# Deeper software pipeline for the gated product in the expert FFN loop: buffers, transposes, second layer, stores and scatters

A Trainium2 kernel in raw Bass, reviewed for correctness before it was run.

## The reference

~~~python
import numpy as np
import jax
import jax.numpy as jnp
def _softmax(x, axis=-1):
    return jax.nn.softmax(x, axis=axis)
def _gelu(x):
    return jax.nn.gelu(x, approximate=True)
def _silu(x):
    return jax.nn.silu(x)
def _sigmoid(x):
    return jax.nn.sigmoid(x)
def _layernorm(x, axis=-1, eps=1e-05):
    m = jnp.mean(x, axis=axis, keepdims=True)
    v = jnp.var(x, axis=axis, keepdims=True)
    return (x - m) / jnp.sqrt(v + eps)
def _scatter_add(tgt, idx, src, axis=0):
    return tgt.at[idx].add(src)
def _segment_sum(src, seg, n):
    return jax.ops.segment_sum(src, seg, n)
kernel_name = 'mk_adaln_ffn_d1_seqx_r2_c25687'
def setup_inputs(seed: int=0):
    np.random.seed(seed)
    _w = jnp.asarray
    def _rec_inputs():
        import jax
        import jax.numpy as jnp
        _rk = jax.random.key(seed)
        x = 8.748e-05 + 1 * jax.random.normal(jax.random.fold_in(_rk, 1), (4, 1024, 1024), jnp.float32)
        _lenS = 1024 - jax.random.randint(jax.random.fold_in(_rk, 7), (4,), 0, max(1, 1024 // 4) + 1, jnp.int32)
        _lenS2 = 1024 - jax.random.randint(jax.random.fold_in(_rk, 8), (4,), 0, max(1, 1024 // 4) + 1, jnp.int32)
        fside_BxSx1_0 = -0.00499425 + 1.0058 * jax.random.normal(jax.random.fold_in(_rk, 11), (4, 1024, 1), jnp.float32)
        cond_2048 = 0.00513981 + 1.0024 * jax.random.normal(jax.random.fold_in(_rk, 12), (4, 1024), jnp.float32)
        return (x, fside_BxSx1_0, cond_2048)
    x, fside_BxSx1_0, cond_2048 = _rec_inputs()
    def _L0_cond_setup():
        import jax, jax.numpy as jnp
        import numpy as np
        G, N, K = (16, 1024, 10240)
        key = jax.random.key(seed)
        k1, k2, k3 = jax.random.split(key, 3)
        return {'emb_s': jax.random.normal(k1, (G, N, 1), dtype=jnp.float32), 'emb_t': jax.random.normal(k2, (G, 1, N), dtype=jnp.float32), 'attention_weights': jax.random.normal(k3, (G, N, N), dtype=jnp.float32), 'k': K}
    _L0_cond_all = _L0_cond_setup()
    _L0_cond_in = {k: v for k, v in _L0_cond_all.items() if k in ()}
    del _L0_cond_all
    def _L0_ffn_setup():
        import jax, jax.numpy as jnp
        import numpy as np
        B, S, H = (4, 1024, 1024)
        E = 8
        F = H // E
        TOPK = 2
        LORA_R = 16
        LORA_SCALE = 1.0
        key = jax.random.key(seed)
        ks = jax.random.split(key, 7)
        x = jax.random.normal(ks[0], (B, S, H), dtype=jnp.float32)
        G = jax.random.normal(ks[1], (H, E), dtype=jnp.float32)
        gate_w = jax.random.normal(ks[2], (E, F, H), dtype=jnp.float32) * np.float32(np.sqrt(2.0 / H))
        up_w = jax.random.normal(ks[3], (E, F, H), dtype=jnp.float32) * np.float32(np.sqrt(2.0 / H))
        down_w = jax.random.normal(ks[4], (E, H, F), dtype=jnp.float32) * np.float32(np.sqrt(2.0 / F))
        lora_A = jax.random.normal(ks[5], (E, LORA_R, H), dtype=jnp.float32) * np.float32(np.sqrt(2.0 / H))
        lora_B = jax.random.normal(ks[6], (E, H, LORA_R), dtype=jnp.float32) * np.float32(np.sqrt(2.0 / LORA_R))
        return {'x': x, 'G': G, 'gate_w': gate_w, 'up_w': up_w, 'down_w': down_w, 'lora_A': lora_A, 'lora_B': lora_B}
    _L0_ffn_all = _L0_ffn_setup()
    _L0_ffn_in = {k: v for k, v in _L0_ffn_all.items() if k in ('G', 'gate_w', 'up_w', 'down_w', 'lora_A', 'lora_B')}
    del _L0_ffn_all
    return {'x': x, 'fside_BxSx1_0': fside_BxSx1_0, 'cond_2048': cond_2048, 'L0_ffn_G': _L0_ffn_in['G'], 'L0_ffn_gate_w': _L0_ffn_in['gate_w'], 'L0_ffn_up_w': _L0_ffn_in['up_w'], 'L0_ffn_down_w': _L0_ffn_in['down_w'], 'L0_ffn_lora_A': _L0_ffn_in['lora_A'], 'L0_ffn_lora_B': _L0_ffn_in['lora_B']}
def reference(x, fside_BxSx1_0, cond_2048, L0_ffn_G, L0_ffn_gate_w, L0_ffn_up_w, L0_ffn_down_w, L0_ffn_lora_A, L0_ffn_lora_B):
    import jax
    import jax.numpy as jnp
    def _L0_cond_ref(emb_s, emb_t, attention_weights, k):
        import jax, jax.numpy as jnp
        import numpy as np
        G, N, K = (16, 1024, 10240)
        g, n = (emb_s.shape[0], emb_s.shape[1])
        adj = emb_s * emb_t
        att = jax.nn.softmax(attention_weights, axis=-1) * (1.0 / np.sqrt(n).astype(np.float32))
        adj = adj * att
        diag = jnp.arange(n)
        adj = adj.at[:, diag, diag].set(-jnp.inf)
        flat = adj.reshape(g, n * n)
        _, idx = jax.lax.top_k(flat, k)
        rows = jnp.arange(g)[:, None]
        out = jnp.zeros((g, n * n), dtype=adj.dtype).at[rows, idx].set(1.0)
        return out.reshape(g, n, n)
    def _L0_ffn_ref(x, G, gate_w, up_w, down_w, lora_A, lora_B):
        import jax, jax.numpy as jnp
        import numpy as np
        B, S, H = (4, 1024, 1024)
        E = 8
        F = H // E
        TOPK = 2
        LORA_R = 16
        LORA_SCALE = 1.0
        scores = jax.nn.softmax(jnp.einsum('bsh,he->bse', x, G), axis=-1)
        value, indices = jax.lax.top_k(scores, TOPK)
        onehot = jax.nn.one_hot(indices, E, dtype=value.dtype)
        w = jnp.einsum('bsk,bske->bse', value, onehot)
        gate = jax.nn.silu(jnp.einsum('bsh,efh->bsef', x, gate_w))
        up = jnp.einsum('bsh,efh->bsef', x, up_w)
        gated = gate * up
        out = jnp.einsum('bsef,bse,ehf->bsh', gated, w, down_w)
        lr = jnp.einsum('bsh,erh->bser', x, lora_A)
        out = out + LORA_SCALE * jnp.einsum('bser,bse,ehr->bsh', lr, w, lora_B)
        return out
    x = x + _L0_ffn_ref(_L0_cond_ref(fside_BxSx1_0, cond_2048[:, None, :], x, 10240), L0_ffn_G, L0_ffn_gate_w, L0_ffn_up_w, L0_ffn_down_w, L0_ffn_lora_A, L0_ffn_lora_B)
    return x
_drawn_inputs = setup_inputs
def setup_inputs(seed=0):
    import zlib
    import numpy as np
    out = dict(_drawn_inputs(seed))
    spreads = {}
    factors = {'L0_ffn_gate_w': 2.778, 'L0_ffn_up_w': 2.766, 'L0_ffn_down_w': 2.764}
    for name, (base, spread) in spreads.items():
        noise = np.random.default_rng([zlib.crc32(name.encode()), seed]).standard_normal(out[name].shape)
        drawn = base * np.exp(spread * noise) if base else spread * noise
        out[name] = jnp.asarray(drawn.astype(out[name].dtype))
    for name, factor in factors.items():
        out[name] = (out[name] * factor).astype(out[name].dtype)
    return out
~~~

## The kernel before

This version passed the check below.

Parts that the change does not touch are left out, as marked.

~~~python
from contextlib import ExitStack
import concourse.bass as bass
from concourse import mybir
ALU = mybir.AluOpType
ACT = mybir.ActivationFunctionType
AX = mybir.AxisListType
F32 = mybir.dt.float32
F16 = mybir.dt.float16
BF16 = mybir.dt.bfloat16
I32 = mybir.dt.int32
U32 = mybir.dt.uint32
P = 128
QUAD = 32
K_TOP = 10240
DVE_COLS = 3072
GUESS = 7.17
SLOPE = 1.3 / 1.92
TINY_SQUARE = 2.0 ** -80
HALF_BIAS = float(127 * 2 ** 22 + 2 ** 22)
TWICE_BIAS = float(254 * 2 ** 23)
TO_WHOLE = 1.5 * 2.0 ** 23
RANGE = 2.0 ** 14
LIFT = 2.0 ** 4
LOWEST_BITS = -8388609
EXPONENT = 0x7F800000
SKIP = 4096.0
AIM = 28.0
BESIDE = 1.0 + 2.0 ** -21
def build(nc, x, side, cond, G, gate_w, up_w, down_w, lora_A, lora_B, out):
    B, S, H = x.shape
    E, F, _ = gate_w.shape
    R = lora_A.shape[1]
    C = S // P
    HT = H // P
    ROLES = 2
    Q = C * ROLES
    PARTS = 3
    VALS = 5
    NV = C * S
    ACT_COLS = NV - DVE_COLS
    COUNTS = 3
    DVE_CUTS = tuple(range(0, DVE_COLS + 1, S))
    ACT_CUTS = tuple(range(DVE_COLS, NV + 1, ACT_COLS // 4))
    DP, AP = len(DVE_CUTS) - 1, len(ACT_CUTS) - 1
    DVE_COUNTS = COUNTS * DP + 3
    ACT_COUNTS = COUNTS * AP
    SUMS = COUNTS + 3
    NEAR = 4
    BELOW_ORDER = (3, 0, 4, 1, 5, 2, 6, 7)
    OWN = DVE_COLS // S
    T = S * ROLES // P + E - 1
    N1 = 2 * F + R
    NG = F + R
    UP_AT, L_AT = F, 2 * F
    L_HI = F + R
    G_AT = L_HI + 2 * R
    NP = G_AT + F + R
    HALF = H // 2
    NX, NY = 3, 2
    PIECES, NC = 2 * C, 2
    assert F == P and E * R == P and E == 8 and C == 8 and B == 4
    SCALE_AT = {(0, 0): 0, (0, 1): 1, (0, 2): 2, (1, 0): 3, (1, 1): 4, (1, 2): 5, (2, 0): 6, (2, 1): 7}
    SIDE_SUM_AT = (1, 3)
    DIAG_AT = 3
    AIM_AT = {(2, 2): 1, (5, 1): 2, (8, 0): 3, (10, 1): 4}
    DVE_COUNT_AT = {(3, 1): (1, 0), (3, 2): (1, 1), (4, 0): (1, 2), (5, 2): (2, 0), (6, 0): (2, 1),
                    (6, 1): (2, 2), (8, 0): (3, 0), (8, 1): (3, 1), (8, 2): (3, 2)}
    ACT_COUNT_AT = {(3, 1): (1, 0), (3, 2): (1, 1), (3, 3): (1, 2), (4, 1): (1, 3), (5, 3): (2, 0),
                    (6, 1): (2, 1), (6, 2): (2, 2), (6, 3): (2, 3), (8, 2): (3, 0), (8, 3): (3, 1),
                    (9, 1): (3, 2), (9, 2): (3, 3)}
    SUM_AT = {(5, 0): 1, (7, 2): 2, (10, 0): 3}
    BELOW_AT = {10: (0, 2), 11: (4,), 12: (6, 7)}
    DVE_BELOW_AT = {(10, 1): 1, (11, 1): 3, (12, 1): 5}
    BEST_AT = {(10, 2): 0, (11, 0): 1, (11, 2): 2, (12, 0): 3, (12, 2): 4, (13, 0): 5, (13, 1): 6, (13, 2): 7}
    NEAREST_AT, NEAREST_SPREAD_AT = (14, 1), (14, 3)
    RANK_AT = {(15, 0): (0, 1), (15, 1): (2, 3)}
    PICK_AT, PICK_SUM_AT = (15, 2), (16, 0)
    MASK_AT = {(16, 1): (0, 1), (16, 2): (2, 3), (17, 0): (4, 5), (17, 1): (6, 7)}
    MASK_SUM_AT = (18, 1)
    CHECK_AT = (18, 2)
    TURN_AT = {(18, 3): 0, (19, 0): 1, (19, 3): 2, (20, 0): 3, (20, 3): 4, (21, 0): 5, (21, 3): 6, (22, 0): 7}
    STORE_MT_AT = {(18, 3): 0, (19, 0): 1, (19, 3): 2, (20, 0): 3, (20, 3): 4, (21, 0): 5, (21, 3): 6, (22, 0): 7}
    MAX_AT = {(19, 2): 0, (20, 0): 1, (20, 1): 2, (20, 2): 3, (21, 0): 4, (21, 2): 5, (22, 0): 6, (22, 2): 7}
    PIECE_AT = {**{j + 1: j for j in range(9)}, **{j + 4: j for j in range(9, PIECES)}}
    PIECES_FIRST = 14
    with ExitStack() as ctx:
        def sb(name, shape, dt):
            return ctx.enter_context(nc.sbuf_tensor(name, shape, dt))
        def ps(name, shape, dt=F32):
            return ctx.enter_context(nc.psum_tensor(name, shape, dt))
        def sem(name):
            return ctx.enter_context(nc.semaphore(name))
        w1 = sb("w1", [P, E, HT, 2, N1], F16)
        wd = sb("wd", [P, E, 2, H], F16)
        lb = sb("lb", [P, E, H], F16)
        v = sb("v", [P, C, S], F32)
        mask = sb("mask", [P, NV], F16)
        t_row = sb("t_row", [P, S], F32)
        xg = sb("xg", [P, NX, H], F16)
        xt = sb("xt", [P, 2, HT, P], F16)
        s_act = sb("s_act", [P, 2, NG], F32)
        g_full = sb("g_full", [P, 2, NG], F32)
        g_parts = sb("g_parts", [P, 2, NP], F16)
        gt = sb("gt", [P, 2, 3, P], F16)
        y = sb("y", [P, NY, H], F32)
        piece = sb("piece", [P, NC, 3, HALF], F32)
        gr_parts = sb("gr_parts", [P, HT, PARTS, E], BF16)
        ident = sb("ident", [P, P], F16)
        ones = sb("ones", [P, P], F32)
        minus_half = sb("minus_half", [P, P], F32)
        ones16 = sb("ones16", [P, P], F16)
        before = sb("before", [P, P], F16)
        slot_no = sb("slot_no", [P, P], F16)
        where = sb("where", [P, 2, 5, T], F32)
        small = sb("small", [P, 352], F32)
        v_flat = v[:, :, :].rearrange("p c s -> p (c s)")
        mt = t_row[:, :].bitcast(F16).rearrange("p (i t k) -> p i t k", i=2, t=HT)
        w1_raw = w1[:, :, :, :, :].rearrange("p e t q n -> p e (t q n)")
        raw_gate = [w1_raw[:, e, 0:2 * H].bitcast(F32) for e in range(E)]
        raw_up = [w1_raw[:, e, 2 * H:4 * H].bitcast(F32) for e in range(E)]
        raw_down = [wd[:, e, :, :].rearrange("p q h -> p (q h)").bitcast(F32) for e in range(E)]
        spare = piece[:, :, :, :].rearrange("p i k h -> p (i k h)")
        raw_A = spare[:, 0:H]
        flat_B = spare[:, H:2 * H]
        raw_B = flat_B.rearrange("p (e j r) -> p e j r", e=E, j=HT)
        ident32 = spare[:, 2 * H:2 * H + P]
        g_raw = spare[:, 2 * H + P:2 * H + P + HT * E].rearrange("p (a e) -> p a e", a=HT)
        g_rest = spare[:, 2 * H + 2 * P:2 * H + 2 * P + HT * E].rearrange("p (a e) -> p a e", a=HT)
        slot_int = spare[:, 2 * H + 3 * P:2 * H + 4 * P]
        unused = xt[:, 0, :, :].rearrange("p t k -> p (t k)").bitcast(BF16)
        parts_B = y[:, :, :].rearrange("p i h -> p (i h)").bitcast(F16)
        B_COLS = 3 * R
        parts_of_B = parts_B[:, 0:E * HT * B_COLS].rearrange("p (g n) -> p g n", n=B_COLS)
        norm_rows = g_full[:, :, :].rearrange("p i n -> p (i n)")[:, 0:2 * P].rearrange("p (k n) -> p k n", k=2)
        pairs_of = lambda c: mask[:, c * S:(c + 2) * S].bitcast(F32)
        places_below = (t_row[:, :], pairs_of(0), pairs_of(OWN))
        below = [places_below[i] for i in (0, 1, 0, 1, 2, 1, 0, 2)]
        diagonals = mask[:, 2 * S:3 * S].bitcast(F32).rearrange("p (j n) -> p j n", j=NEAR)
        unread = [mask[:, j * NEAR * P:(j + 1) * NEAR * P] for j in range(NEAR)]
        eq_slot = mask[:, 0:Q * P].rearrange("p (q k) -> p q k", q=Q)
        at = Q * P
        eq_tile = mask[:, at:at + Q * T].rearrange("p (q j) -> p q j", q=Q)
        at += Q * T
        table = mask[:, at:at + Q * T * VALS].rearrange("p (q j n) -> p q j n", q=Q, j=T)
        at += Q * T * VALS
        vals = mask[:, at:at + Q * VALS].rearrange("p (c r n) -> p c r n", c=C, r=ROLES)
        at += Q * VALS
        chosen = mask[:, at:at + Q * E].rearrange("p (c r e) -> p c r e", c=C, r=ROLES)
        at += Q * E
        both = mask[:, at:at + (C + 1) * E].rearrange("p (c e) -> p c e", c=C + 1)
        at += (C + 1) * E
        at += at % 2
        free = [at]
        def temp(n, dt=F32):
            free[0] += 2 * n
# ... lines 156 to 196 left out
        put_row = [table_of(n, 1, I32) for n in range(B)]
        g_scale = [table_of(n, 2) for n in range(B)]
        y_scale = [table_of(n, 3) for n in range(B)]
        expert = [table_of(n, 4, I32) for n in range(B)]
# ... lines 201 to 205 left out
        whole = lambda b: b[:, :, :].rearrange("p a b -> p (a b)").rearrange("p (t k) -> p t k", t=HT)
        blocks = lambda b: b.bitcast(F16).rearrange("p (t k) -> p t k", t=HT)
        blocks_of = lambda b: b[:, :, :].rearrange("p a b -> p (a b)").bitcast(F16).rearrange(
            "p (e j k) -> p e j k", e=2, j=HT)
        l1 = [pa[:, i, 0:N1] for i in range(2)]
        xt_ps = blocks(pb[:, 0, :])
        gt_ps = blocks(pb[:, 1, :])[:, 0:3, :]
        mt_ps = blocks(pd[:, :])
        spread_ps = pd[:, 0:NEAR * P]
# ... lines 215 to 220 left out
        mask_rows = [nc.dram_tensor(f"mask_rows{i}", [S, H], F16, kind="Internal").ap() for i in range(2)]
        put_rows = [nc.dram_tensor(f"put_rows{i}", [ROLES * S, H], F32, kind="Internal").ap() for i in range(2)]
# ... lines 223 to 253 left out
        xt_turned, xt_ready, l1_done, silu_done = (
            sem(n) for n in ("xt_turned", "xt_ready", "l1_done", "silu_done"))
        g_ready, gt_turned, gt_ready, y_done, y_ready = (
            sem(n) for n in ("g_ready", "gt_turned", "gt_ready", "y_done", "y_ready"))
        x_rows = x.rearrange("b (p c) h -> b p c h", c=C)
        out_rows = out.rearrange("b (p c) h -> b p c h", c=C)
# ... lines 260 to 271 left out
        def _(sp):
# ... lines 273 to 297 left out
            def load_piece(n, j):
                u = PIECES * n + j
                at, c, half = u % NC, j // 2, j % 2
                cols = slice(half * HALF, (half + 1) * HALF)
                if u >= NC:
                    sp.wait_ge(piece_stored[at], 16 * (u // NC))
                sp.dma_start(piece[:, at, 0, :], x_rows[n][:, c, cols]).then_inc(piece_landed[at], 16)
                for r in range(ROLES):
                    sp.dma_start(piece[:, at, 1 + r, :],
                                 put_roles[n % 2][r][:, c, cols]).then_inc(piece_landed[at], 16)
            def store_piece(n, j):
                u = PIECES * n + j
# ... lines 310 to 359 left out
        def _(pool):
            nc.gpsimd.memset(ones[:, :], 1.0)
            nc.gpsimd.memset(ones16[:, :], 1.0)
            nc.gpsimd.memset(ident[:, :], 0.0)
            nc.gpsimd.memset(ident32, 0.0)
            nc.gpsimd.memset(before[:, :], 1.0)
# ... lines 366 to 371 left out
            pool.drain()
            for eye in (ident[:, :], ident32):
                nc.gpsimd.affine_select(out=eye, in_=eye, compare_op=ALU.not_equal, fill=1.0, base=0,
                                        pattern=[[-1, P]], channel_multiplier=1)
# ... lines 376 to 408 left out
            for k in range(PARTS):
                nc.gpsimd.tensor_copy(gr_parts[:, :, k, :], rest_of)
                pool.drain()
                if k < PARTS - 1:
                    nc.gpsimd.tensor_tensor(g_rest, rest_of, gr_parts[:, :, k, :], ALU.subtract)
                    pool.drain()
                    rest_of = g_rest
# ... lines 416 to 423 left out
            nc.gpsimd.tensor_tensor(parts_of_B[:, :, 2 * R:3 * R], flat_B.rearrange("p (g r) -> p g r", r=R),
                                    parts_of_B[:, :, 0:R], ALU.subtract)
            pool.drain()
            pool.sem_inc(b_cut, 1)
            def gather(n, i):
# ... lines 429 to 431 left out
                pool.indirect_dma_start(
                    out=xg[:, g % NX, :], out_offset=None, in_=mask_rows[n % 2],
                    in_offset=bass.IndirectOffsetOnAxis(ap=mask_row[n][:, i:i + 1], axis=0),
                    bounds_check=S - 1, oob_is_err=False).then_inc(gathered[g % NX], 16)
            def put_out(n, i):
                g = tile(n, i)
                pool.wait_ge(y_ready, 2 * (g + 1))
# ... lines 439 to 442 left out
            def sum_piece(n, j):
                u = PIECES * n + j
                at = u % NC
                pool.wait_ge(piece_landed[at], 48 * (u // NC + 1))
                nc.gpsimd.tensor_tensor(piece[:, at, 0, :], piece[:, at, 0, :], piece[:, at, 1, :],
                                        ALU.add).then_inc(half_summed, 1)
                pool.wait_ge(half_summed, u + 1)
                nc.gpsimd.tensor_tensor(piece[:, at, 0, :], piece[:, at, 0, :], piece[:, at, 2, :],
                                        ALU.add).then_inc(summed_piece, 1)
            for n in range(B):
                pool.wait_ge(routed, n + 1)
                pool.wait_ge(mask_stored, 16 * (n + 1))
                for i in range(NX):
                    gather(n, i)
                if n >= 2:
                    pool.wait_ge(summed_piece, PIECES * (n - 1))
                for i in range(T):
                    if i == DIAG_AT and n + 1 < B:
                        diagonal(n + 1)
                    if i + NX < T:
                        gather(n, i + NX)
                    if i >= 3:
                        put_out(n, i - 3)
                    if n + 1 < B and i in BELOW_AT:
                        for q in BELOW_AT[i]:
                            below_third(n + 1, q)
                    if n > 0 and i in PIECE_AT:
                        sum_piece(n - 1, PIECE_AT[i])
                for i in range(T - 3, T):
                    put_out(n, i)
        @block.tensor
        def _(pe):
            pe.wait_ge(consts_ready, 1)
            def sum_one(n, k, at):
                pe.wait_ge(dve_counted, DVE_COUNTS * n + at)
                pe.matmul(total, ones[:, :], one_cnt, start=True, stop=True).then_inc(summed, 1)
            def sum_side(n):
                sum_one(n, 0, 1)
            def sum_count(n, k):
                pe.wait_ge(dve_counted, DVE_COUNTS * n + 1 + DP * k)
                pe.matmul(totals[:, 0:DP], ones[:, :], dve_cnt, start=True, stop=True)
                pe.wait_ge(act_counted, ACT_COUNTS * n + AP * k)
                pe.matmul(totals[:, DP:DP + AP], minus_half[:, :], act_cnt, start=True, stop=True).then_inc(summed, 1)
            def sum_pick(n):
                sum_one(n, COUNTS + 1, 1 + DP * COUNTS + 1)
            def sum_mask(n):
                sum_one(n, COUNTS + 2, 1 + DP * COUNTS + 2)
            def spread_nearest(n):
                pe.wait_ge(nearest_ready, n + 1)
                pe.matmul(spread_ps, ones[:, :], diagonals.rearrange("p j n -> p (j n)"),
                          start=True, stop=True).then_inc(nearest_spread, 1)
            def spread_norms():
                pe.wait_ge(norms_ready, 1)
                pe.matmul(pd[:, 0:2 * P], ones[:, :], norm_rows.rearrange("p k n -> p (k n)"),
                          start=True, stop=True).then_inc(norms_spread, 1)
            def turn_expert(e):
                pe.wait_ge(w_landed[e], 48)
                for i, (raw, bank) in enumerate(((raw_gate[e], pa), (raw_up[e], pb), (raw_down[e], pc))):
                    if e > 0:
                        pe.wait_ge(lo_cut, 3 * (e - 1) + i + 1)
                    for t in range(HT):
                        last = pe.transpose(whole(bank)[:, t, :], raw[:, t * P:(t + 1) * P], ident32)
                    last.then_inc(w_turned, 1)
            def turn_lora():
                pe.wait_ge(lo_cut, 3 * E - 2)
                pe.wait_ge(a_landed, 16)
                for t in range(HT):
                    last = pe.transpose(whole(pa)[:, t, :], raw_A[:, t * P:(t + 1) * P], ident32)
                last.then_inc(a_turned, 1)
                pe.wait_ge(b_cut, 1)
                for k in range(E // 2):
# ... lines 514 to 520 left out
                    for q in range(2 * HT):
                        at = (2 * HT * k + q) * B_COLS
                        last = pe.transpose(bank[:, q // HT, q % HT, :], parts_B[:, at:at + P], ident[:, :])
                    last.then_inc(b_turned, 1)
            def turn_mask(n, c):
                pe.wait_ge(mask_ready, n + 1)
                if n > 0 or c > 0:
                    pe.wait_ge(mt_ready, C * n + c)
                for t in range(HT):
                    last = pe.transpose(mt_ps[:, t, :], mask[:, c * S + t * P:c * S + (t + 1) * P],
                                        ident[:, :])
                last.then_inc(mask_turned, 1)
            def score(n, c):
                pe.wait_ge(mt_ready, C * n + c + 1)
                for t in range(HT):
                    last = pe.matmul(pm[:, c * PARTS * E:(c + 1) * PARTS * E], mt[:, c % 2, t, :],
                                     gr_parts[:, t, :, :].rearrange("p k e -> p (k e)"),
                                     start=(t == 0), stop=(t == HT - 1))
                if c == C - 1:
                    last.then_inc(scores_ready, 1)
            def rank(n):
                pe.wait_ge(chosen_ready, n + 1)
                flat = both.rearrange("p c e -> p (c e)")
                pe.matmul(ranks.rearrange("p c e -> p (c e)"), before[:, :], flat, start=True, stop=False)
                for c in range(C):
                    last = pe.matmul(ranks[:, c + 1:C + 1, :], ones16[:, :],
                                     both[:, c:c + 1, :].to_broadcast([P, C - c, E]),
                                     start=False, stop=(c == C - 1))
                last.then_inc(ranked, 1)
            def place_slots(n):
                pe.wait_ge(table_ready, n + 1)
                for q in range(Q):
                    last = pe.matmul(slots_ps.rearrange("p j n -> p (j n)"), eq_slot[:, q, :],
                                     table[:, q, :, :].rearrange("p j n -> p (j n)"),
                                     start=(q == 0), stop=(q == Q - 1))
                last.then_inc(slots_ready, 1)
            def turn_x(n, i):
                g = tile(n, i)
# ... lines 559 to 561 left out
                for t in range(HT):
                    last = pe.transpose(xt_ps[:, t, :], xg[:, g % NX, t * P:(t + 1) * P], ident[:, :])
                last.then_inc(xt_turned, 1)
            def load_expert(n, i):
                return pe.value_load(expert[n][0:1, i:i + 1], min_val=0, max_val=E - 1)
            def first_layer(n, i, e):
                g = tile(n, i)
                pe.wait_ge(xt_ready, g + 1)
                if g >= 2:
                    pe.wait_ge(g_ready, g - 1)
                for t in range(HT):
                    for k in range(2):
                        last = pe.matmul(l1[g % 2], xt[:, g % 2, t, :],
                                         w1[:, bass.ds(e, 1), t, k, :].rearrange("p o n -> p (o n)"),
                                         start=(t == 0 and k == 0), stop=(t == HT - 1 and k == 1))
                last.then_inc(l1_done, 1)
            def turn_g(n, i):
                g = tile(n, i)
                pe.wait_ge(g_ready, g + 1)
                if g > 0:
                    pe.wait_ge(gt_ready, g)
                for k, at in enumerate((G_AT, 0, F)):
                    last = pe.transpose(gt_ps[:, k, :], g_parts[:, g % 2, at:at + P], ident[:, :])
                last.then_inc(gt_turned, 1)
            def second_layer(n, i, e):
                g = tile(n, i)
                pe.wait_ge(gt_ready, g + 1)
                for half in range(2):
                    cols = slice(half * HALF, (half + 1) * HALF)
                    if g > 0:
                        pe.wait_ge(y_ready, 2 * (g - 1) + half + 1)
                    high, low, lora = (gt[:, g % 2, k, :] for k in range(3))
                    own = lambda w: w.rearrange("p o h -> p (o h)")
                    pe.matmul(pc[:, half, :], high, own(wd[:, bass.ds(e, 1), 0, cols]), start=True, stop=False)
                    pe.matmul(pc[:, half, :], high, own(wd[:, bass.ds(e, 1), 1, cols]), start=False, stop=False)
                    pe.matmul(pc[:, half, :], low, own(wd[:, bass.ds(e, 1), 0, cols]), start=False, stop=False)
                    pe.matmul(pc[:, half, :], lora, own(lb[:, bass.ds(e, 1), cols]),
                              start=False, stop=True).then_inc(y_done, 1)
            turn_expert(0)
            sum_side(0)
            for k in range(1, COUNTS + 1):
                sum_count(0, k)
            spread_nearest(0)
# ... lines 605 to 621 left out
            for n in range(B):
                pe.wait_ge(routed, n + 1)
                turn_x(n, 0)
                turn_x(n, 1)
                experts = {}
                more = n + 1 < B
                def between(i, spot):
# ... lines 629 to 632 left out
                    if (i, spot) in SUM_AT:
                        sum_count(n + 1, SUM_AT[i, spot])
                    if (i, spot) == NEAREST_SPREAD_AT:
                        spread_nearest(n + 1)
                    if (i, spot) == PICK_SUM_AT:
                        sum_pick(n + 1)
                    if (i, spot) == MASK_SUM_AT:
                        sum_mask(n + 1)
                    if (i, spot) in TURN_AT:
                        c = TURN_AT[i, spot]
                        turn_mask(n + 1, c)
                        if c > 0:
                            score(n + 1, c - 1)
                for i in range(T):
                    experts[i] = load_expert(n, i)
                    first_layer(n, i, experts[i])
                    between(i, 0)
                    if i + 2 < T:
                        turn_x(n, i + 2)
                    between(i, 1)
                    if i >= 1:
                        turn_g(n, i - 1)
                    between(i, 2)
                    if i >= 2:
                        second_layer(n, i - 2, experts[i - 2])
                    between(i, 3)
                if more:
                    score(n + 1, C - 1)
                turn_g(n, T - 1)
                second_layer(n, T - 2, experts[T - 2])
                if more:
                    rank(n + 1)
                second_layer(n, T - 1, experts[T - 1])
                if more:
                    place_slots(n + 1)
        @block.scalar
        def _(act):
            def exponential(n, c):
                act.wait_ge(max_ready, C * n + c + 1)
                nc.scalar.activation(v[:, c, :], v[:, c, :], ACT.Exp, bias=neg_max[:, c:c + 1],
                                     accum_out=row_sum[:, c:c + 1]).then_inc(exp_done, 1)
            def count(n, k, p):
                if p == 0:
                    if k == 1:
                        act.wait_ge(diag_done, n + 1)
                    act.wait_ge(threshold_ready, COUNTS * n + k)
                cols = slice(ACT_CUTS[p], ACT_CUTS[p + 1])
                nc.scalar.activation(mask[:, cols], v_flat[:, cols], ACT.Sign, bias=t_at[k - 1], scale=-1.0,
                                     accum_out=act_cnt[:, p:p + 1]).then_inc(act_counted, 1)
# ... lines 682 to 715 left out
            def silu(n, i):
                g = tile(n, i)
                act.wait_ge(l1_done, g + 1)
                nc.scalar.activation(s_act[:, g % 2, 0:F], l1[g % 2][:, 0:F], ACT.Silu,
                                     scale=d1).then_inc(silu_done, 1)
            def store_y(n, i, half):
                g = tile(n, i)
                act.wait_ge(y_done, 2 * g + half + 1)
# ... lines 724 to 760 left out
            for k in range(1, E // 2):
                store_lora(k)
            for c in range(C):
                exponential(1, c)
            for n in range(B):
                more = n + 1 < B
                def between(i, spot):
                    if more and (i, spot) in ACT_COUNT_AT:
                        k, p = ACT_COUNT_AT[i, spot]
                        count(n + 1, k, p)
                    if more and (i, spot) in STORE_MT_AT:
                        store_mt(n + 1, STORE_MT_AT[i, spot])
                store_xt(n, 0)
                store_xt(n, 1)
                for i in range(T):
                    silu(n, i)
                    between(i, 0)
                    if i + 2 < T:
                        store_xt(n, i + 2)
                    between(i, 1)
                    if i >= 2:
                        store_y(n, i - 2, 0)
                    between(i, 2)
                    if i >= 2:
                        store_y(n, i - 2, 1)
                    between(i, 3)
                store_y(n, T - 2, 0)
                store_y(n, T - 2, 1)
                if more:
                    probabilities(n + 1)
                store_y(n, T - 1, 0)
                store_y(n, T - 1, 1)
                if n + 2 < B:
                    for c in range(C):
                        exponential(n + 2, c)
        @block.vector
        def _(dve):
            V = nc.vector
            def maximum(n, c):
                dve.wait_ge(x_landed[c], 16 * (n + 1))
                V.tensor_reduce(neg_max[:, c:c + 1], v[:, c, :], AX.X, ALU.max,
                                negate=True).then_inc(max_ready, 1)
            def side_sum(n):
                dve.wait_ge(side_landed, 16 * (n + 1))
                dve.wait_ge(t_landed, 16 * (n + 1))
                V.tensor_reduce(one_cnt, side_t, AX.X, ALU.add,
                                apply_absolute_value=True).then_inc(dve_counted, 1)
# ... lines 808 to 820 left out
            LACK = P * ACT_COLS / 2 - float(K_TOP)
            def aim(n, k):
# ... lines 823 to 841 left out
                elif k == 3:
                    V.tensor_scalar(miss_2, raw_miss, LACK, None, ALU.add)
                    V.tensor_scalar(miss_aim, raw_miss, LACK + AIM, None, ALU.add)
                    V.tensor_tensor(t_step, t_at[1], t_at[0], ALU.subtract)
                    dve.drain()
                    V.tensor_tensor(miss_step, miss_1, miss_2, ALU.subtract)
                    V.tensor_tensor(reach, t_step, miss_aim, ALU.mult)
                    dve.drain()
# ... lines 850 to 879 left out
            def nearest_below(n):
                dve.drain()
                V.max(nearest, best)
                dve.drain()
                V.tensor_tensor(diagonals, ident[:, :].unsqueeze(1).to_broadcast([P, NEAR, P]),
                                nearest[:, 0:NEAR].unsqueeze(2).to_broadcast([P, NEAR, P]),
                                ALU.mult).then_inc(nearest_ready, 1)
# ... lines 887 to 925 left out
            def general_mask(n):
# ... lines 927 to 972 left out
                dve.drain()
                V.tensor_tensor(tab[:, 0:P], tab[:, P:2 * P], ident[:, :], ALU.mult)
                dve.drain()
                V.tensor_reduce(quota, tab[:, 0:P], AX.X, ALU.add)
                dve.drain()
                V.tensor_tensor(quota, eq_cnt, quota, ALU.subtract)
                dve.drain()
                V.tensor_tensor(quota, quota, gt_all, ALU.subtract)
                dve.drain()
                V.tensor_scalar(quota, quota, float(K_TOP), None, ALU.add)
# ... lines 983 to 1004 left out
            def cut_low(e):
                for i, (bank, high, low) in enumerate((
# ... lines 1007 to 1011 left out
                    V.scalar_tensor_tensor(low, whole(bank), s2 if i == 2 else s1, high, ALU.mult,
                                           ALU.subtract).then_inc(lo_cut, 1)
            def cut_lora_low():
                dve.wait_ge(a_high, 1)
                V.scalar_tensor_tensor(xt[:, 1, :, :], whole(pa), s1, xt[:, 0, :, :], ALU.mult,
                                       ALU.subtract).then_inc(a_low, 1)
                dve.drain()
                V.tensor_copy(w1[:, :, :, 1, L_AT:L_AT + R],
                              xt[:, 1, :, :].rearrange("p t (e r) -> p e t r", e=E)).then_inc(lora_ready, 1)
            def largest_norms():
# ... lines 1022 to 1024 left out
                dve.drain()
                V.tensor_tensor(norm_rows, ident[:, :].unsqueeze(1).to_broadcast([P, 2, P]),
                                norms.unsqueeze(2).to_broadcast([P, 2, P]), ALU.mult).then_inc(norms_ready, 1)
            def make_scales():
# ... lines 1029 to 1052 left out
            def choose(n):
# ... lines 1054 to 1063 left out
                V.tensor_tensor(logits, logits, top8[:, :, 0:1].to_broadcast([P, C, E]),
                                ALU.subtract).then_inc(logits_ready, 1)
                number = expert_no.unsqueeze(1).to_broadcast([P, C, E])
                for r in range(ROLES):
# ... lines 1068 to 1073 left out
            def weigh(n):
# ... lines 1075 to 1093 left out
                for k in range(PARTS):
                    V.tensor_copy(vals[:, :, :, 1 + k], pair)
                    if k < PARTS - 1:
                        dve.drain()
                        V.tensor_tensor(pair, pair, vals[:, :, :, 1 + k], ALU.subtract)
                        dve.drain()
                for r in range(ROLES):
# ... lines 1101 to 1143 left out
                dve.drain()
                V.tensor_scalar(expert[n], expert_f, float(E - 1), None, ALU.min)
            def take_slots(n):
                dve.wait_ge(slots_ready, n + 1)
                pair = slots_ps[:, :, 0]
                V.tensor_scalar(none_here, pair, 0.0, SKIP, ALU.is_equal, ALU.mult)
                V.tensor_scalar(second_here, pair, float(S), -float(S), ALU.is_gt, ALU.mult)
                V.tensor_reduce(y_scale[n], slots_ps[:, :, 1:1 + PARTS], AX.X, ALU.add)
                V.tensor_scalar(g_scale[n], slots_ps[:, :, 4], one_scale, None, ALU.mult)
                dve.drain()
                V.tensor_scalar(y_scale[n], y_scale[n], y_unscale, None, ALU.mult)
                V.scalar_tensor_tensor(none_here, none_here, -1.0, pair, ALU.add, ALU.add)
                dve.drain()
                V.tensor_copy(put_row[n], none_here)
                V.tensor_tensor(mask_row[n], none_here, second_here, ALU.add)
                dve.drain()
                dve.sem_inc(routed, 1)
            def gate(n, i):
                g = tile(n, i)
                dve.wait_ge(silu_done, g + 1)
                if g >= 2:
                    dve.wait_ge(gt_turned, g - 1)
                V.scalar_tensor_tensor(g_full[:, g % 2, :], l1[g % 2][:, F:N1], g_scale[n][:, i:i + 1],
                                       s_act[:, g % 2, :], ALU.mult, ALU.mult)
                V.scalar_tensor_tensor(g_parts[:, g % 2, G_AT:NP], l1[g % 2][:, F:N1],
                                       g_scale[n][:, i:i + 1], s_act[:, g % 2, :], ALU.mult, ALU.mult)
                V.tensor_scalar(g_parts[:, g % 2, L_HI:G_AT].rearrange("p (k r) -> p k r", k=2),
                                l1[g % 2][:, L_AT:N1].unsqueeze(1).to_broadcast([P, 2, R]),
                                g_scale[n][:, i:i + 1], None, ALU.mult)
                dve.drain()
                V.tensor_tensor(g_parts[:, g % 2, 0:F + R], g_full[:, g % 2, :],
                                g_parts[:, g % 2, G_AT:NP], ALU.subtract).then_inc(g_ready, 1)
            def store_gt(n, i):
                g = tile(n, i)
                dve.wait_ge(gt_turned, g + 1)
                if g >= 2:
                    dve.wait_ge(y_done, 2 * (g - 1))
                V.tensor_copy(gt[:, g % 2, :, :], gt_ps).then_inc(gt_ready, 1)
            def route(n):
                choose(n)
                weigh(n)
                place_pairs(n)
                fill_table(n)
                take_slots(n)
            for c in range(C):
                maximum(0, c)
            side_sum(0)
            for c in range(C):
                scale_rows(0, c)
            for k in range(1, COUNTS + 1):
                aim(0, k)
                for p in range(DP):
# ... lines 1196 to 1218 left out
            for n in range(B):
# ... lines 1220 to 1233 left out
                    if here in DVE_BELOW_AT:
                        below_third(n + 1, DVE_BELOW_AT[here])
                    if here in BEST_AT:
                        take_best(n + 1, BEST_AT[here])
                    if here == NEAREST_AT:
                        nearest_below(n + 1)
                    if here in RANK_AT:
                        rank_nearest(n + 1, RANK_AT[here])
                    if here == PICK_AT:
                        pick(n + 1)
                    if here in MASK_AT:
                        make_mask(n + 1, MASK_AT[here])
                    if here == CHECK_AT:
                        check_mask(n + 1)
                    if n + 2 < B and here in MAX_AT:
                        maximum(n + 2, MAX_AT[here])
                for i in range(T):
                    between(i, 0)
                    gate(n, i)
                    between(i, 1)
                    if i >= 1:
                        store_gt(n, i - 1)
                    between(i, 2)
                store_gt(n, T - 1)
                if more:
                    route(n + 1)
            for c in range(C):
                dve.wait_ge(last_x_landed[c], 16)
                dve.wait_ge(rows_landed[c], 32)
                for r in range(ROLES):
                    last = V.tensor_tensor(v[:, c, :], v[:, c, :], last_put[c][r], ALU.add)
                    if r + 1 < ROLES:
                        dve.drain()
                last.then_inc(last_summed, 1)
_INS = ['x', 'fside_BxSx1_0', 'cond_2048', 'L0_ffn_G', 'L0_ffn_gate_w', 'L0_ffn_up_w',
        'L0_ffn_down_w', 'L0_ffn_lora_A', 'L0_ffn_lora_B']
_OUTS = [((4, 1024, 1024), 'float32')]
def kernel(**inputs):
    import numpy as _np
    import concourse.bacc as _bacc
    from concourse import mybir as _mybir
    from concourse.bass_utils import run_bass_kernel_spmd as _run
    nc = _bacc.Bacc("TRN2", target_bir_lowering=False, num_devices=1)
    arrays, args = {}, []
    for name in _INS:
        a = _np.ascontiguousarray(inputs[name])
        arrays[f"in_{name}_dram"] = a
        args.append(nc.dram_tensor(f"in_{name}_dram", a.shape, _mybir.dt.from_np(a.dtype),
                                   kind="ExternalInput").ap())
    for i, (shape, dtype) in enumerate(_OUTS):
        dt = _mybir.dt.from_np(_np.dtype(dtype))
        args.append(nc.dram_tensor(f"out_{i}_dram", shape, dt, kind="ExternalOutput").ap())
# ... lines 1286 to 1289 left out
~~~

## The change

The change gives the tensor engine one more tile of slack between the gating done on the vector engine and the transpose of its result. `turn_g`, `store_gt`, `second_layer`, `store_y` and `put_out` each run one tile later. `g_parts` therefore gets three slots (`NG_PARTS`). To pay for the third slot in a nearly full SBUF, `g_full` shrinks to one slot and the start-up scratch `norm_rows` moves onto `g_parts`.

~~~diff
--- before.py
+++ after.py
@@ -55,8 +55,9 @@
     L_HI = F + R
     G_AT = L_HI + 2 * R
     NP = G_AT + F + R
     HALF = H // 2
+    NG_PARTS = 3
     NX, NY = 3, 2
     PIECES, NC = 2 * C, 2
     assert F == P and E * R == P and E == 8 and C == 8 and B == 4
     SCALE_AT = {(0, 0): 0, (0, 1): 1, (0, 2): 2, (1, 0): 3, (1, 1): 4, (1, 2): 5, (2, 0): 6, (2, 1): 7}
@@ -98,10 +99,10 @@
         t_row = sb("t_row", [P, S], F32)
         xg = sb("xg", [P, NX, H], F16)
         xt = sb("xt", [P, 2, HT, P], F16)
         s_act = sb("s_act", [P, 2, NG], F32)
-        g_full = sb("g_full", [P, 2, NG], F32)
-        g_parts = sb("g_parts", [P, 2, NP], F16)
+        g_full = sb("g_full", [P, NG], F32)
+        g_parts = sb("g_parts", [P, NG_PARTS, NP], F16)
         gt = sb("gt", [P, 2, 3, P], F16)
         y = sb("y", [P, NY, H], F32)
         piece = sb("piece", [P, NC, 3, HALF], F32)
         gr_parts = sb("gr_parts", [P, HT, PARTS, E], BF16)
@@ -130,9 +131,9 @@
         unused = xt[:, 0, :, :].rearrange("p t k -> p (t k)").bitcast(BF16)
         parts_B = y[:, :, :].rearrange("p i h -> p (i h)").bitcast(F16)
         B_COLS = 3 * R
         parts_of_B = parts_B[:, 0:E * HT * B_COLS].rearrange("p (g n) -> p g n", n=B_COLS)
-        norm_rows = g_full[:, :, :].rearrange("p i n -> p (i n)")[:, 0:2 * P].rearrange("p (k n) -> p k n", k=2)
+        norm_rows = g_parts[:, :, :].rearrange("p i n -> p (i n)").bitcast(F32)[:, 0:2 * P].rearrange("p (k n) -> p k n", k=2)
         pairs_of = lambda c: mask[:, c * S:(c + 2) * S].bitcast(F32)
         places_below = (t_row[:, :], pairs_of(0), pairs_of(OWN))
         below = [places_below[i] for i in (0, 1, 0, 1, 2, 1, 0, 2)]
         diagonals = mask[:, 2 * S:3 * S].bitcast(F32).rearrange("p (j n) -> p j n", j=NEAR)
@@ -460,16 +461,16 @@
                     if i == DIAG_AT and n + 1 < B:
                         diagonal(n + 1)
                     if i + NX < T:
                         gather(n, i + NX)
-                    if i >= 3:
-                        put_out(n, i - 3)
+                    if i >= 4:
+                        put_out(n, i - 4)
                     if n + 1 < B and i in BELOW_AT:
                         for q in BELOW_AT[i]:
                             below_third(n + 1, q)
                     if n > 0 and i in PIECE_AT:
                         sum_piece(n - 1, PIECE_AT[i])
-                for i in range(T - 3, T):
+                for i in range(T - 4, T):
                     put_out(n, i)
         @block.tensor
         def _(pe):
             pe.wait_ge(consts_ready, 1)
@@ -580,9 +581,9 @@
                 pe.wait_ge(g_ready, g + 1)
                 if g > 0:
                     pe.wait_ge(gt_ready, g)
                 for k, at in enumerate((G_AT, 0, F)):
-                    last = pe.transpose(gt_ps[:, k, :], g_parts[:, g % 2, at:at + P], ident[:, :])
+                    last = pe.transpose(gt_ps[:, k, :], g_parts[:, g % NG_PARTS, at:at + P], ident[:, :])
                 last.then_inc(gt_turned, 1)
             def second_layer(n, i, e):
                 g = tile(n, i)
                 pe.wait_ge(gt_ready, g + 1)
@@ -649,16 +650,18 @@
                     between(i, 0)
                     if i + 2 < T:
                         turn_x(n, i + 2)
                     between(i, 1)
-                    if i >= 1:
-                        turn_g(n, i - 1)
+                    if i >= 2:
+                        turn_g(n, i - 2)
                     between(i, 2)
-                    if i >= 2:
-                        second_layer(n, i - 2, experts[i - 2])
+                    if i >= 3:
+                        second_layer(n, i - 3, experts[i - 3])
                     between(i, 3)
                 if more:
                     score(n + 1, C - 1)
+                turn_g(n, T - 2)
+                second_layer(n, T - 3, experts[T - 3])
                 turn_g(n, T - 1)
                 second_layer(n, T - 2, experts[T - 2])
                 if more:
                     rank(n + 1)
@@ -777,14 +780,16 @@
                     between(i, 0)
                     if i + 2 < T:
                         store_xt(n, i + 2)
                     between(i, 1)
-                    if i >= 2:
-                        store_y(n, i - 2, 0)
+                    if i >= 3:
+                        store_y(n, i - 3, 0)
                     between(i, 2)
-                    if i >= 2:
-                        store_y(n, i - 2, 1)
+                    if i >= 3:
+                        store_y(n, i - 3, 1)
                     between(i, 3)
+                store_y(n, T - 3, 0)
+                store_y(n, T - 3, 1)
                 store_y(n, T - 2, 0)
                 store_y(n, T - 2, 1)
                 if more:
                     probabilities(n + 1)
@@ -1160,20 +1165,20 @@
                 dve.sem_inc(routed, 1)
             def gate(n, i):
                 g = tile(n, i)
                 dve.wait_ge(silu_done, g + 1)
-                if g >= 2:
-                    dve.wait_ge(gt_turned, g - 1)
-                V.scalar_tensor_tensor(g_full[:, g % 2, :], l1[g % 2][:, F:N1], g_scale[n][:, i:i + 1],
+                if g >= NG_PARTS:
+                    dve.wait_ge(gt_turned, g - NG_PARTS + 1)
+                V.scalar_tensor_tensor(g_full[:, :], l1[g % 2][:, F:N1], g_scale[n][:, i:i + 1],
                                        s_act[:, g % 2, :], ALU.mult, ALU.mult)
-                V.scalar_tensor_tensor(g_parts[:, g % 2, G_AT:NP], l1[g % 2][:, F:N1],
+                V.scalar_tensor_tensor(g_parts[:, g % NG_PARTS, G_AT:NP], l1[g % 2][:, F:N1],
                                        g_scale[n][:, i:i + 1], s_act[:, g % 2, :], ALU.mult, ALU.mult)
-                V.tensor_scalar(g_parts[:, g % 2, L_HI:G_AT].rearrange("p (k r) -> p k r", k=2),
+                V.tensor_scalar(g_parts[:, g % NG_PARTS, L_HI:G_AT].rearrange("p (k r) -> p k r", k=2),
                                 l1[g % 2][:, L_AT:N1].unsqueeze(1).to_broadcast([P, 2, R]),
                                 g_scale[n][:, i:i + 1], None, ALU.mult)
                 dve.drain()
-                V.tensor_tensor(g_parts[:, g % 2, 0:F + R], g_full[:, g % 2, :],
-                                g_parts[:, g % 2, G_AT:NP], ALU.subtract).then_inc(g_ready, 1)
+                V.tensor_tensor(g_parts[:, g % NG_PARTS, 0:F + R], g_full[:, :],
+                                g_parts[:, g % NG_PARTS, G_AT:NP], ALU.subtract).then_inc(g_ready, 1)
             def store_gt(n, i):
                 g = tile(n, i)
                 dve.wait_ge(gt_turned, g + 1)
                 if g >= 2:
@@ -1250,11 +1255,12 @@
                 for i in range(T):
                     between(i, 0)
                     gate(n, i)
                     between(i, 1)
-                    if i >= 1:
-                        store_gt(n, i - 1)
+                    if i >= 2:
+                        store_gt(n, i - 2)
                     between(i, 2)
+                store_gt(n, T - 2)
                 store_gt(n, T - 1)
                 if more:
                     route(n + 1)
             for c in range(C):
~~~

## The check

The check is the build for the chip, then a run in the instruction-level simulator with its race detector on. The run must end, and the outputs must be finite and agree with the reference within bounds. The ways it can end:

A. it passes
B. a data race: two accesses to the same memory (SBUF, PSUM or DRAM) that nothing orders, a PSUM bank conflict among them
C. a semaphore race: a wait that different increments can meet, or an increment or clear that is not ordered with a wait and can change what the wait sees
D. deadlock or hang: instructions wait on each other for ever, whether the build finds the cycle, the simulator stops, or the run times out
E. NaN or inf turns up in an output or on the way
F. wrong values: finite, but they differ from the reference by more than the check allows
G. a read of memory that was never written or still holds another tile's data, or an access out of bounds
H. the build refuses the kernel: no space, an operand or instruction that the hardware rules do not allow, or a check of the builder such as low-precision accumulation
I. the chip stops the program with an error

## The review, before the run

T = 1024·2/128 + 7 = 23 tiles per batch entry, and g counts tiles over all four entries.

**`g_full`, now one slot (least trusted).** Only the vector engine touches it. In `gate(g)` a `scalar_tensor_tensor` writes it, `dve.drain()` follows, and the closing `tensor_tensor` reads it.
- The read is after the drain. Two successive writes have that drain between them.
- The open pair is `gate(g)`'s closing read against `gate(g+1)`'s first write. No drain stands there, and no semaphore covers it. `silu_done` for g+1 leads back only to `g_ready` of g-1, and `gt_turned` reaches only g-2.
- Only the in-order vector queue orders this pair. A later instruction's writes cannot overtake an earlier one's reads, so the values are safe. The Trainium skill's VectorE page warns of same-engine read-after-write, which is the opposite direction.
- The remaining risk is a detector that also wants a fence for write-after-read on one engine.

**`g_parts`, three slots.** `gate(g)` waits `gt_turned >= g - NG_PARTS + 1`, so tile g-3 has been transposed, and tile g-3 is the last user of slot g % 3. PE runs `turn_g(g-3)` in its trip i-1, before anything that needs `gate(g)`. All index sites use `g % NG_PARTS`. The transposes read columns 176:304, 0:128 and 128:256, and the gate's writes to 0:144, 144:176 and 176:320 cover them.

**`norm_rows` on `g_parts`.** 3·320 fp16 is 480 fp32 and 256 are needed. PE reads it before `norms_spread`, which the scale computation should wait for long before `gate(0)`. That wait is in omitted lines, but the old alias on `g_full` needed the same order.

**`gt` and its PSUM bank.** `turn_g(g)` waits `gt_ready >= g`, so the previous copy has left bank `pb[:, 1]`. `store_gt(g)` waits `y_done >= 2(g-1)`, so `second_layer(g-2)` has finished with the slot.

**`l1` and `s_act`.** `first_layer(g)` still waits `g_ready >= g-1`, so `gate(g-2)` is done. `silu` follows `l1_done`. Two slots still suffice.

**`pc`, `y` and the scatter.** `second_layer`, `store_y` and `put_out` all move by one tile, so their mutual distances are unchanged. `store_y(g-3)` needs `put_out(g-5)`, which Pool issues one trip earlier.

**Deadlock, steady state.** `turn_g(i-2)` needs `gate(i-2)`, which `first_layer(i)` has already waited for. It also needs `store_gt(i-3)`, done in DVE trip i-1. `store_gt(i-2)` needs `turn_g(i-2)` in the same trip and `second_layer(i-4)` in PE trip i-1. The `between` hooks keep their positions relative to these calls.

**Deadlock, tail.**
- PE runs `turn_g(21)`, `second_layer(20)`, `turn_g(22)`, `second_layer(21)`, `rank`, `second_layer(22)`.
- DVE runs `store_gt(21)`, which needs `second_layer(19)` from the loop. Then comes `store_gt(22)`, which needs `second_layer(20)`, issued before `turn_g(22)`. Then `route`.
- ACT runs `store_y` for 20 and 21, `probabilities`, then 22. Pool puts 19 to 22.
- Every wait points at work already issued, and each tile appears exactly once per stage (loop plus tail gives 23).

**Semaphores.** `gt_turned` is raised only by PE, in order. Totals per entry do not change, so later entries' thresholds hold.

**Space.** `g_full` plus `g_parts` goes from 1152 + 1280 to 576 + 1920 bytes, 64 more. The visible SBUF tensors sum to about 212,700 bytes, against about 208 KiB usable. Keeping two `g_full` slots would not have fitted.

**Numerics.** The same operations run on the same operands, so nothing should move. Expert registers live one trip longer, four at once.

Chances: A 0.73, B 0.17, C 0.01, D 0.04, E 0.005, F 0.015, G 0.005, H 0.02, I 0.005.

Forecast: A

## The result

The version failed with a data race.

~~~text
RaceCondition: Single-core race (core 0)
WRITE(g_full) without proper synchronization with prior op READ(g_full) which is DVE instruction #211, but this WRITE is only synchronized with DVE instructions through #210.
Prior Instruction I-21405 : DVE TensorTensor out=[dt.float16@g_parts_set:[[960, 128], [1, 144]]] in=[dt.float32@g_full_set:[[144, 128], [1, 144]], dt.float16@g_parts_set+176:[[960, 128], [1, 144]]] op=AluOpType.subtract  update:S[g_ready]++1
Current Instruction I-21410 : DVE TensorScalarPtr wait:S[silu_done]>=2 out=[dt.float32@g_full_set:[[144, 128], [1, 144]]] in=[dt.float32@pa_set+640:[[1024, 128], [1, 144]], dt.float32@where_set+47:[[230, 128], [1, 1]], dt.float32@s_act_set+144:[[288, 128], [1, 144]]] op0=AluOpType.mult reverse0=False op1=AluOpType.mult reverse1=False apply_transpose=False is_tensor_scalar_addr=False is_scalar_tensor_tensor=True is_tensor_tensor_scan=False negate_second_output=False 
~~~

## The repair

A later version passed the same check. Against the failing version:

~~~diff
--- before.py
+++ after.py
@@ -1159,18 +1159,20 @@
                 V.tensor_scalar(y_scale[n], y_scale[n], y_unscale, None, ALU.mult)
                 V.scalar_tensor_tensor(none_here, none_here, -1.0, pair, ALU.add, ALU.add)
                 dve.drain()
                 V.tensor_copy(put_row[n], none_here)
                 V.tensor_tensor(mask_row[n], none_here, second_here, ALU.add)
                 dve.drain()
                 dve.sem_inc(routed, 1)
             def gate(n, i):
                 g = tile(n, i)
+                if g > 0:
+                    dve.wait_ge(g_ready, g)
                 dve.wait_ge(silu_done, g + 1)
                 if g >= NG_PARTS:
                     dve.wait_ge(gt_turned, g - NG_PARTS + 1)
                 V.scalar_tensor_tensor(g_full[:, :], l1[g % 2][:, F:N1], g_scale[n][:, i:i + 1],
                                        s_act[:, g % 2, :], ALU.mult, ALU.mult)
                 V.scalar_tensor_tensor(g_parts[:, g % NG_PARTS, G_AT:NP], l1[g % 2][:, F:N1],
                                        g_scale[n][:, i:i + 1], s_act[:, g % 2, :], ALU.mult, ALU.mult)
                 V.tensor_scalar(g_parts[:, g % NG_PARTS, L_HI:G_AT].rearrange("p (k r) -> p k r", k=2),
                                 l1[g % 2][:, L_AT:N1].unsqueeze(1).to_broadcast([P, 2, R]),
~~~

## Why

**The pair.** The message names a write and an earlier read of `g_full`, both on the vector engine.

- The read is DVE instruction #211, the `TensorTensor` that writes `g_parts_set` from its start and raises `g_ready`. That is the last statement of `gate`, on slot 0 of `g_parts`.
- The write carries `wait:S[silu_done]>=2`. `gate` waits `silu_done >= g + 1`, so this is tile g = 1. Its operands `pa_set+640` and `s_act_set+144` agree: both are slot 1.
- Slot 0 before tile 1 is tile 0. The pair is therefore the closing `tensor_tensor` of `gate(0, 0)` and the first `scalar_tensor_tensor` of `gate(0, 1)`.

**Why they meet.** The change makes `g_full` one slot: `g_full = sb("g_full", [P, NG], F32)`. Every tile now writes the same 144 columns that the tile before it read last.

**Why nothing orders them.** `gate(0, 0)` runs three writes, a `dve.drain()`, and then the closing read. The drain covers what stands before it, which fits the message's "only synchronized with DVE instructions through #210". The read, #211, comes after it. The fences printed in front of the next write are these:

- `dve.wait_ge(silu_done, g + 1)` leads through `silu(1)` and `l1_done` to `first_layer(1)`. That waits on `g_ready` only `if g >= 2`, and then only for `g - 1`, which is tile g-2.
- `dve.wait_ge(gt_turned, g - NG_PARTS + 1)` applies only from g = 3, and reaches tile g-3.
- `store_gt(n, i - 2)` runs only from i = 2, so it is absent here. In later trips it stands after `gate(i)` and waits for the transpose of tile i-2.

None of them reaches tile g-1. Only the order of the vector queue remains, and the detector does not count it. Other neighbouring tiles within one batch entry have the same gap unless something in a `between` hook closes it, such as the drain at the head of `nearest_below`.

**Why the old version passed.** With two slots the colliding tiles were g and g-2. For those, `first_layer(g)` waits `g_ready >= g - 1`, the old gate waited `gt_turned >= g - 1`, and the drain inside `gate(g-1)` stood between them. The second slot also kept each write away from the read that no fence covered.

The later schedule is not the cause. With one slot and the old schedule, `gate(1)` would still precede `store_gt(0)` and the same pair would be open (by reading, not run).

**The repair.** It adds two lines at the head of `gate`:

`if g > 0:` / `dve.wait_ge(g_ready, g)`

Each gate raises `g_ready` once, on its closing `tensor_tensor`. The value g therefore means that tiles 0 to g-1 have completed, including the read of `g_full` in tile g-1. The write then has a real predecessor. The count g runs on across batch entries, so `gate(n + 1, 0)` is covered too.

The wait cannot hang. The instruction that raises the semaphore stands earlier in the same queue, and its own drain and waits come before it.

This is a true ordering by a completion semaphore, not a way round the check. The diff contains nothing else. The three slots of `g_parts`, the moved `norm_rows`, and the later `turn_g`, `store_gt`, `second_layer`, `store_y` and `put_out` stay as they were, and the later version passed with them.

**Not settled.** The run stopped at the first race, so it does not show whether the values would have been right. A `dve.drain()` at the head of `gate` might also have satisfied the detector (not run). The cost of the extra wait is not shown.

## On a chip

Harm on the chip is not shown. The Trainium skill's page "VectorE: DVE Perf Modes" measures stale data for a same-engine read after a write with no semaphore, but measures nothing for this opposite order, and other skill pages call the vector queue strict FIFO. A late write overtaking the earlier read looks unlikely by that, though no page or run excludes it.

## The review in hindsight

The review named the exact pair and then chose A with 0.73, leaving B at 0.17. It wrote: "The open pair is `gate(g)`'s closing read against `gate(g+1)`'s first write. No drain stands there, and no semaphore covers it." It also traced correctly that `silu_done` reaches only the tile two before the write.

The forecast rested on "Only the in-order vector queue orders this pair. A later instruction's writes cannot overtake an earlier one's reads, so the values are safe." That answers whether the values would be right. The check also runs a race detector. The review did name a detector that wants a fence here as the remaining risk, but gave a data race only 0.17, with nothing to show that queue order on one engine satisfies the detector for a write after a read.

The visible code gave a hint. In the printed parts the vector program drains between its dependent steps, and the old two-slot `g_full` put a drain and semaphore waits between a read and the next write of its slot. No printed line of the old version leaned on queue order for this buffer. Having found that no fence covered the pair, the review should have put B first.

The rest held: `g_parts`, the `gt` and `pc` orders, the absence of deadlock and the space all stood in the version that passed.

## What to carry to other kernels

When a double buffer is cut to one slot, list the last read of each trip against the first write of the next, even when both are on one engine. The second slot may have been what kept an unfenced pair apart. This race detector did not accept vector queue order for a write after a read; the version that passed added a wait on a completion semaphore, and a drain that stands before the read does not cover that read. Once a pair on the vector queue is found with no drain between its two sides and no wait that leads back to the earlier one, forecast the race, whatever the values would be.
